# A change to a kernel

A Trainium2 kernel in raw Bass. Each change is traced through the code before it is run; then its result is given, and at the end why.

## The inputs

From the reference program:

~~~python
kernel_name = 'mk_seq_postln_d1_jaxref_r4_e7b352'
~~~

The reference program's inputs, by name, type and shape:

~~~text
L0_attn_x: float32 [1, 4096, 256]
L0_attn_time_decay: float32 [256]
L0_attn_time_first: float32 [256]
L0_attn_time_mix_k: float32 [1, 1, 256]
L0_attn_time_mix_v: float32 [1, 1, 256]
L0_attn_time_mix_r: float32 [1, 1, 256]
L0_attn_Wk: float32 [256, 256]
L0_attn_Wv: float32 [256, 256]
L0_attn_Wr: float32 [256, 256]
L0_attn_Wo: float32 [256, 256]
L0_ffn_w_gate: int32 [768, 256]
L0_ffn_w_up: int32 [768, 256]
L0_ffn_w_down: int32 [256, 768]
~~~

## The kernel

This version passes the check below. Parts that the changes do not touch are left out, as marked.

~~~python
import concourse.bass as bass
from concourse import mybir
from contextlib import ExitStack
def rwkv_swiglu_kernel(nc: bass.Bass, xT: bass.AP, x: bass.AP, params: bass.AP, wk: bass.AP, wv: bass.AP,
                       wr: bass.AP, wo: bass.AP, wg: bass.AP, wu: bass.AP, wd: bass.AP, out: bass.AP):
    f32 = mybir.dt.float32
    f32r = mybir.dt.float32r
    i32 = mybir.dt.int32
    ALU = mybir.AluOpType
    ACT = mybir.ActivationFunctionType
    P = 128
# ... lines 12 to 18 stand in the diff
    NH = 3
    SCALE = 1.0 / 127.0
    EPS = 1e-5
    EXACT = 4096.0
    START = -1e38
    DECAY, FIRST, MIX = 0, 1, 2
    K, V, R = range(3)
    IN_NEW, IN_OLD, OUT_OLD, OUT_NEW = range(4)
    xT_v = xT.rearrange("(h p) t -> p h t", p=P)
    x_v = x.rearrange("(n p) c -> p n c", p=P)
    out_v = out.rearrange("(n p) c -> p n c", p=P)
    ctx = ExitStack()
    with ctx:
        def sb(name, shape, dt=f32):
            return ctx.enter_context(nc.sbuf_tensor(name, shape, dt))
        def ps(name, shape):
            return ctx.enter_context(nc.psum_tensor(name, shape, f32))
# ... lines 36 to 41 stand in the diff
        neg_decay = sb("neg_decay", [P, CH])
        eps = sb("eps", [P, 1])
        wkT = sb("wkT", [P, CH, C])
        wrT = sb("wrT", [P, CH, C])
        wvT = sb("wvT", [P, CH, C])
        woT = sb("woT", [P, CH, C])
        wg_i = sb("wg_i", [P, CH, H], i32)
        wu_i = sb("wu_i", [P, CH, H], i32)
        wd_i = sb("wd_i", [P, NM, C], i32)
        wg_r = sb("wg_r", [P, CH, H], f32r)
        wu_r = sb("wu_r", [P, CH, H], f32r)
        wd_r = sb("wd_r", [P, NM, C], f32r)
# ... lines 54 to 67 stand in the diff
        wts = sb("wts", [P, 4, CH, N])
        kv = sb("kv", [P, CH, N])
        num = sb("num", [P, CH, N])
        num2 = sb("num2", [P, CH, N])
        den = sb("den", [P, CH, N])
        rec = sb("rec", [P, CH, N])
        recv = sb("recv", [P, CH, N])
        rwkv = sb("rwkv", [P, CH, N])
        res1 = sb("res1", [P, NT, C])
        stats1 = sb("stats1", [P, NT, 6])
        mv1 = sb("mv1", [P, NT, 2])
        lnv1 = sb("lnv1", [P, NT])
        rstd1 = sb("rstd1", [P, NT])
        shift1 = sb("shift1", [P, NT])
        x1 = sb("x1", [P, NT, C])
        x1hi = sb("x1hi", [P, CH, N], f32r)
        x1lo = sb("x1lo", [P, CH, N], f32r)
        act = sb("act", [P, 2, N])
        hid = sb("hid", [P, NH, N])
        hhi = sb("hhi", [P, NM, N], f32r)
        hlo = sb("hlo", [P, NM, N], f32r)
        res2 = sb("res2", [P, NT, C])
        stats2 = sb("stats2", [P, NT, 6])
        mv2 = sb("mv2", [P, NT, 2])
        lnv2 = sb("lnv2", [P, NT])
        rstd2 = sb("rstd2", [P, NT])
        shift2 = sb("shift2", [P, NT])
        y = sb("y", [P, NT, C])
        bank_a = ps("bank_a", [P, 2, N])
        bank_b = ps("bank_b", [P, 2, N])
        bank_c = ps("bank_c", [P, 2, N])
        bank_d = ps("bank_d", [P, 2, N])
        attn = bank_b[:, :, :].rearrange("p b (n c) -> p (b n) c", c=C)
        ffn = bank_a[:, :, :].rearrange("p b (n c) -> p (b n) c", c=C)
        par_in = sem("par_in")
# ... lines 103 to 108 stand in the diff
        decay_exp = sem("decay_exp")
        decay_ready = sem("decay_ready")
        consts_ready = sem("consts_ready")
        ident_zero = sem("ident_zero")
        ident_ready = sem("ident_ready")
# ... lines 114 to 123 stand in the diff
        k_ready = sem("k_ready")
        r_ready = sem("r_ready")
        v_ready = sem("v_ready")
        pmax_carried = sem("pmax_carried")
# ... lines 128 to 131 left out
        state_carried = sem("state_carried")
# ... lines 133 to 139 left out
        ln_ready = sem("ln_ready")
        rec_ready = sem("rec_ready")
        recv_ready = sem("recv_ready")
        gated = sem("gated")
        rwkv_ready = sem("rwkv_ready")
        attn_ready = sem("attn_ready")
        res1_ready = sem("res1_ready")
        stats1_ready = sem("stats1_ready")
        mv1_ready = sem("mv1_ready")
# ... lines 149 to 151 left out
        x1_ready = sem("x1_ready")
        x1T_ready = sem("x1T_ready")
        x1hi_ready = sem("x1hi_ready")
        x1lo_ready = sem("x1lo_ready")
# ... lines 156 to 159 left out
        hhi_ready = sem("hhi_ready")
        hlo_ready = sem("hlo_ready")
        hlo_last_ready = sem("hlo_last_ready")
        ffn_ready = sem("ffn_ready")
        res2_ready = sem("res2_ready")
        stats2_ready = sem("stats2_ready")
        mv2_ready = sem("mv2_ready")
        lnv2_ready = sem("lnv2_ready")
        rstd2_ready = sem("rstd2_ready")
        shift2_ready = sem("shift2_ready")
        y_ready = sem("y_ready")
# ... lines 171 to 190 stand in the diff
            load_xrow(0)
            sp.dma_start(woT[:, :, :], wo.rearrange("(h p) d -> p h d", p=P)).then_inc(wo_in, 16)
# ... lines 193 to 202 stand in the diff
            store(NC - 1)
            sp.wait_ge(stored, 16 * NC)
        @block.gpsimd
# ... lines 206 to 227 stand in the diff
                diff(c, 1)
                for i in range(3):
                    for h in range(CH):
                        mixing(c, i, h)
            def round_(j, ffn, nxt):
                if nxt and first(j):
                    mix_chunk(j + 1)
                if ffn:
                    for m in range(4):
                        low_part(j - 1, m)
                if not first(j):
                    numerator(j, 0)
                    numerator(j, 1)
                if ffn:
# ... lines 242 to 248 stand in the diff
            nc.gpsimd.memset(ident[:, :], 0.0).then_inc(ident_zero, 1)
            pool.wait_ge(ident_zero, 1)
# ... lines 251 to 263 stand in the diff
        @block.scalar
        def _(sc):
# ... lines 266 to 277 stand in the diff
                    for h in range(CH):
                        scale_dx(c, i, h)
            def norm1(c):
                sc.wait_ge(shift1_ready, c + 1)
# ... lines 282 to 290 stand in the diff
                    if not first(c):
# ... lines 292 to 332 stand in the diff
                    if ffn:
                        silu(j - 1, m)
                    if m == 0:
                        receptance(j, 0)
                    if ffn and m > 0:
# ... lines 338 to 349 stand in the diff
                    hid_high(j - 1, NM - 1)
# ... lines 351 to 356 stand in the diff
                if ffn:
                    rstd(j - 1, mv2, lnv2, rstd2, mv2_ready, lnv2_ready, rstd2_ready)
                rstd(j, mv1, lnv1, rstd1, mv1_ready, lnv1_ready, rstd1_ready)
                norm1(j)
                if nxt:
                    weights(j + 1, 0)
                x1_high(j, 0)
                x1_high(j, 1)
                if nxt:
                    weights(j + 1, 1)
            def exact_ffn_weights():
                sc.wait_ge(ffn_in, 48)
# ... lines 369 to 394 stand in the diff
                silu(NC - 1, m)
                if m > 0:
                    hid_high(NC - 1, m - 1)
                if m == 2:
                    norm2(NC - 2, range(NT))
# ... lines 400 to 507 stand in the diff
                dve.wait_ge(up_ready, c * NM + (m + 1))
                if m >= NH:
# ... lines 510 to 535 stand in the diff
                    if ffn:
# ... lines 537 to 558 left out
                if first(j):
# ... lines 560 to 564 left out
                if ffn:
                    last_low_part(j - 1)
                divide(j, 1)
                if ffn:
                    residual2(j - 1)
# ... lines 570 to 581 stand in the diff
                if ffn:
                    shift_rows2(j - 1)
                if nxt:
# ... lines 585 to 588 left out
                    exp_args(j + 1, 1, (IN_NEW, IN_OLD))
                x1_low(j, 0)
                x1_low(j, 1)
# ... lines 592 to 612 stand in the diff
            dve.wait_ge(decay_ready, 1)
# ... lines 614 to 616 left out
            gaps(0, 1)
# ... lines 618 to 644 stand in the diff
                        if not (isinstance(c, int) and c < 2):
                            pe.wait_ge(res2_ready, (c - 1) * 2)
                    elif i == V:
                        pe.wait_ge(num_parts, c * CH)
                for d in halves:
# ... lines 650 to 672 stand in the diff
            def gate_up(c, tiles, full):
                if 0 in tiles:
                    if first(c):
                        pe.wait_ge(gap_ready, 2 * CH)
                    elif not (isinstance(c, int) and c == NC - 1):
                        pe.wait_ge(gap_ready, c * CH + 2 * CH)
                for m in tiles:
                    for w, bank, ready in ((wg_f if full else wg_r, bank_a, gate_ready),
                                           (wu_f if full else wu_r, bank_b, up_ready)):
                        if not (first(c) and m < 2):
                            pe.wait_ge(act_ready if bank is bank_a else hid_ready, c * NM + (m - 1))
                        for part, part_ready in ((x1hi, x1hi_ready), (x1lo, x1lo_ready)):
# ... lines 685 to 692 stand in the diff
            def down(c, full):
                w = wd_f if full else wd_r
                pe.wait_ge(act_ready, c * NM + NM)
                for m in range(NM):
                    pe.wait_ge(hhi_ready, c * NM + (m + 1))
                    if m < NM - 1:
# ... lines 699 to 717 stand in the diff
            def round_(j, ffn, nxt):
                if ffn:
                    with pe.If(any_wide == 0):
# ... lines 721 to 755 stand in the diff
            with pe.Else():
                ffn_products(NC, True)
def kernel(**inputs):
# ... lines 759 to 764 left out
    xT[:, 1:] = x.T
    arrays = {
        "xT": xT,
        "x": x,
        "params": np.stack([a["attn_time_decay"], a["attn_time_first"], a["attn_time_mix_k"].reshape(-1),
                            a["attn_time_mix_v"].reshape(-1), a["attn_time_mix_r"].reshape(-1)])
                  .reshape(5, -1, 128).transpose(2, 0, 1),
        "wk": a["attn_Wk"].T, "wv": a["attn_Wv"].T, "wr": a["attn_Wr"].T, "wo": a["attn_Wo"].T,
        "wg": a["ffn_w_gate"].T, "wu": a["ffn_w_up"].T, "wd": a["ffn_w_down"].T,
# ... lines 774 to 782 left out
~~~

## The check

Each version is built for the chip and then run in the instruction-level simulator with its race detector on. The run must end, and the outputs must be finite and agree with the reference within bounds. A version can fail by a data race, a semaphore race, a deadlock, NaN or inf, wrong values, a read of memory that it has not written, or a refusal by the build. The simulator fills memory that was never written with NaN and refuses most reads of bytes that still belong to an earlier tile.

## Change 1, to the kernel above

~~~diff
--- before.py
+++ after.py
@@ -12,7 +12,7 @@
     T, C = x.shape
     H = wd.shape[0]
     N = 512
-    NC = T // N
+    NC = T // N + 1
     CH = C // P
     NT = N // P
     NM = H // P
@@ -36,6 +36,7 @@
         def sem(name):
             return ctx.enter_context(nc.semaphore(name))
         xt = sb("xt", [P, CH, N + 1])
+        xt0 = sb("xt0", [P, CH, N // 2 + 1])
         xrow = sb("xrow", [P, NT, C])
         par = sb("par", [P, 5, CH])
         decay = sb("decay", [P, CH])
@@ -54,14 +55,16 @@
         wg_f = wg_i[:, :, :].bitcast(f32)
         wu_f = wu_i[:, :, :].bitcast(f32)
         wd_f = wd_i[:, :, :].bitcast(f32)
-        neg_exact = sb("neg_exact", [P, 1])
-        excess = sb("excess", [P, 3, 2])
+        squares = sb("squares", [P, 6])
+        squares_max = sb("squares_max", [P, 1])
+        out_of_range = sb("out_of_range", [P, 1])
         ones = sb("ones", [P, 1])
-        excess_sum = sb("excess_sum", [1, 1])
         wide = sb("wide", [1, 1], i32)
         ident = sb("ident", [P, P])
         dx = sb("dx", [P, CH, N])
         mix = sb("mix", [P, 3, CH, N])
+        dx0 = sb("dx0", [P, CH, N // 2])
+        mix0 = sb("mix0", [P, 3, CH, N // 2])
         pmax = sb("pmax", [P, CH, N + 1])
         state = sb("state", [P, 2, CH, N + 1])
         gap = sb("gap", [P, CH, N])
@@ -103,6 +106,7 @@
         proj_in = sem("proj_in")
         wo_in = sem("wo_in")
         ffn_in = sem("ffn_in")
+        xt0_in = sem("xt0_in")
         xt_in = sem("xt_in")
         xrow_in = sem("xrow_in")
         stored = sem("stored")
@@ -114,10 +118,13 @@
         state_zero = sem("state_zero")
         ffn_w_ready = sem("ffn_w_ready")
         ffn_w_f32_ready = sem("ffn_w_f32_ready")
-        excess_ready = sem("excess_ready")
-        excess_total = sem("excess_total")
-        excess_reduced = sem("excess_reduced")
+        squares_ready = sem("squares_ready")
+        squares_max_ready = sem("squares_max_ready")
+        out_of_range_ready = sem("out_of_range_ready")
+        out_of_range_total = sem("out_of_range_total")
         wide_ready = sem("wide_ready")
+        dx0_ready = sem("dx0_ready")
+        mixed0 = sem("mixed0")
         dx_ready = sem("dx_ready")
         dx_scaled = sem("dx_scaled")
         mixed = sem("mixed")
@@ -171,20 +178,30 @@
         block = ctx.enter_context(nc.Block())
         def first(c):
             return isinstance(c, int) and c == 0
+        def steps(c):
+            return N // 2 if isinstance(c, int) and c in (0, NC - 1) else N
+        def start(c):
+            return 0 if first(c) else c * N - N // 2
+        def halved(c):
+            return N // steps(c)
         @block.sync
         def _(sp):
+            def rows(c):
+                return bass.ds(0 if first(c) else c * NT - NT // 2, steps(c) // P)
             def load_xt(c):
-                if not first(c):
-                    sp.wait_ge(mixed, c * (3 * CH))
-                sp.dma_start(xt[:, :, :], xT_v[:, :, bass.ds(c * N, N + 1)]).then_inc(xt_in, 16)
+                if not (isinstance(c, int) and c == 1):
+                    sp.wait_ge(mixed, (c - 1) * (3 * CH))
+                sp.dma_start(xt[:, :, 0:steps(c) + 1],
+                             xT_v[:, :, bass.ds(start(c), steps(c) + 1)]).then_inc(xt_in, 16)
             def load_xrow(c):
                 if not first(c):
                     sp.wait_ge(res1_ready, c * 2)
-                sp.dma_start(xrow[:, :, :], x_v[:, bass.ds(c * NT, NT), :]).then_inc(xrow_in, 16)
+                sp.dma_start(xrow[:, 0:steps(c) // P, :],
+                             x_v[:, rows(c), :]).then_inc(xrow_in, 16)
             def store(c):
                 sp.wait_ge(y_ready, c * NT + NT)
-                sp.dma_start(out_v[:, bass.ds(c * NT, NT), :], y[:, :, :]).then_inc(stored, 16)
-            load_xt(0)
+                sp.dma_start(out_v[:, rows(c), :], y[:, 0:steps(c) // P, :]).then_inc(stored, 16)
+            sp.dma_start(xt0[:, :, :], xT_v[:, :, 0:steps(0) + 1]).then_inc(xt0_in, 16)
             sp.dma_start(wkT[:, :, :], wk.rearrange("(h p) d -> p h d", p=P)).then_inc(proj_in, 16)
             sp.dma_start(wrT[:, :, :], wr.rearrange("(h p) d -> p h d", p=P)).then_inc(proj_in, 16)
             sp.dma_start(wvT[:, :, :], wv.rearrange("(h p) d -> p h d", p=P)).then_inc(proj_in, 16)
@@ -193,10 +210,14 @@
             load_xt(1)
             load_xt(2)
             load_xrow(1)
-            with sp.Fori(3, NC) as c:
+            def loads_and_store(c):
                 load_xt(c)
                 load_xrow(c - 1)
                 store(c - 3)
+            loads_and_store(3)
+            with sp.Fori(4, NC - 1) as c:
+                loads_and_store(c)
+            loads_and_store(NC - 1)
             load_xrow(NC - 1)
             store(NC - 3)
             store(NC - 2)
@@ -206,22 +227,26 @@
         def _(pool):
             def diff(c, h):
                 if h == 0:
-                    pool.wait_ge(xt_in, c * 16 + 16)
-                nc.gpsimd.tensor_tensor(dx[:, h, :], xt[:, h, 1:N + 1], xt[:, h, 0:N],
+                    pool.wait_ge(xt_in, c * 16)
+                n = steps(c)
+                nc.gpsimd.tensor_tensor(dx[:, h, 0:n], xt[:, h, 1:n + 1], xt[:, h, 0:n],
                                         ALU.subtract).then_inc(dx_ready, 1)
             def mixing(c, i, h):
                 pool.wait_ge(dx_scaled, (c - 1) * (3 * CH) + (i * CH + h + 1))
-                nc.gpsimd.tensor_tensor(mix[:, i, h, :], mix[:, i, h, :], xt[:, h, 0:N],
+                n = steps(c)
+                nc.gpsimd.tensor_tensor(mix[:, i, h, 0:n], mix[:, i, h, 0:n], xt[:, h, 0:n],
                                         ALU.add).then_inc(mixed, 1)
             def numerator(c, h):
                 pool.wait_ge(num_parts, c * CH + (h + 1))
-                nc.gpsimd.tensor_tensor(num[:, h, :], num[:, h, :], num2[:, h, :],
+                n = steps(c)
+                nc.gpsimd.tensor_tensor(num[:, h, 0:n], num[:, h, 0:n], num2[:, h, 0:n],
                                         ALU.add).then_inc(num_ready, 1)
             def low_part(c, m):
                 pool.wait_ge(hhi_ready, c * NM + (m + 1))
                 if not first(c):
                     pool.wait_ge(ffn_ready, c * 2)
-                nc.gpsimd.tensor_tensor(hlo[:, m, :], hid[:, m % NH, :], hhi[:, m, :].bitcast(f32),
+                n = steps(c)
+                nc.gpsimd.tensor_tensor(hlo[:, m, 0:n], hid[:, m % NH, 0:n], hhi[:, m, 0:n].bitcast(f32),
                                         ALU.subtract).then_inc(hlo_ready, 1)
             def mix_chunk(c):
                 diff(c, 0)
@@ -242,7 +267,6 @@
                     low_part(j - 1, 4)
                 if nxt and not first(j):
                     mix_chunk(j + 1)
-            nc.gpsimd.dma_start(par[:, :, :], params).then_inc(par_in, 16)
             nc.gpsimd.dma_start(wg_i[:, :, :], wg.rearrange("(h p) n -> p h n", p=P)).then_inc(ffn_in, 16)
             nc.gpsimd.dma_start(wu_i[:, :, :], wu.rearrange("(h p) n -> p h n", p=P)).then_inc(ffn_in, 16)
             nc.gpsimd.dma_start(wd_i[:, :, :], wd.rearrange("(m p) c -> p m c", p=P)).then_inc(ffn_in, 16)
@@ -251,13 +275,14 @@
             nc.gpsimd.affine_select(out=ident[:, :], in_=ident[:, :], compare_op=ALU.not_equal, fill=1.0, base=0,
                                     pattern=[[-1, P]], channel_multiplier=1).then_inc(ident_ready, 1)
             round_(0, False, True)
-            pool.wait_ge(excess_ready, 6)
             pool.wait_ge(ffn_w_ready, 3)
             for w_int, w_f32 in ((wg_i, wg_f), (wu_i, wu_f), (wd_i, wd_f)):
                 nc.gpsimd.tensor_copy(w_f32, w_int[:, :, :]).then_inc(ffn_w_f32_ready, 1)
             round_(1, True, True)
-            with pool.Fori(2, NC - 1) as j:
+            round_(2, True, True)
+            with pool.Fori(3, NC - 2) as j:
                 round_(j, True, True)
+            round_(NC - 2, True, True)
             round_(NC - 1, True, False)
             for m in range(NM - 1):
                 low_part(NC - 1, m)
@@ -266,12 +291,15 @@
             def weight(c, i, h):
                 sc.wait_ge(args_ready, c * (4 * CH) + (h * 4 + i + 1))
                 old = i in (IN_OLD, OUT_OLD)
-                nc.scalar.activation(wts[:, i, h, :], wts[:, i, h, :], ACT.Exp,
+                n = steps(c)
+                nc.scalar.activation(wts[:, i, h, 0:n], wts[:, i, h, 0:n], ACT.Exp,
                                      scale=-1.0 if old else 1.0).then_inc(wts_ready, 1)
             def scale_dx(c, i, h):
-                sc.wait_ge(dx_ready, c * CH + (h + 1))
-                sc.wait_ge([k_ready, v_ready, r_ready][i], c * CH)
-                nc.scalar.activation(mix[:, i, h, :], dx[:, h, :], ACT.Copy,
+                sc.wait_ge(dx_ready, (c - 1) * CH + (h + 1))
+                if not (isinstance(c, int) and c == 1):
+                    sc.wait_ge([k_ready, v_ready, r_ready][i], c * CH)
+                n = steps(c)
+                nc.scalar.activation(mix[:, i, h, 0:n], dx[:, h, 0:n], ACT.Copy,
                                      scale=par[:, MIX + i, h:h + 1]).then_inc(dx_scaled, 1)
             def scale_chunk(c):
                 for i in range(3):
@@ -282,9 +310,9 @@
                 if not first(c):
                     sc.wait_ge(x1T_ready, c * CH)
                     sc.wait_ge(res2_ready, c * 2)
-                for q in range(NT):
+                for q in range(steps(c) // P):
                     nc.scalar.activation(x1[:, q, :], res1[:, q, :], ACT.Identity, bias=shift1[:, q:q + 1],
-                                         scale=rstd1[:, q:q + 1]).then_inc(x1_ready, 1)
+                                         scale=rstd1[:, q:q + 1]).then_inc(x1_ready, halved(c))
             def norm2(c, rows):
                 if 0 in rows:
                     sc.wait_ge(shift2_ready, c + 1)
@@ -292,41 +320,48 @@
                         sc.wait_ge(stored, c * 16)
                 for q in rows:
                     nc.scalar.activation(y[:, q, :], res2[:, q, :], ACT.Identity, bias=shift2[:, q:q + 1],
-                                         scale=rstd2[:, q:q + 1]).then_inc(y_ready, 1)
+                                         scale=rstd2[:, q:q + 1]).then_inc(y_ready, halved(c))
             def reciprocal(c, h):
                 sc.wait_ge(den_ready, c * CH + (h + 1))
                 if not first(c):
                     sc.wait_ge(rwkv_ready, c * CH)
-                nc.scalar.activation(rec[:, h, :], den[:, h, :], ACT.Ln, scale=2.0).then_inc(ln_ready, 1)
+                n = steps(c)
+                nc.scalar.activation(rec[:, h, 0:n], den[:, h, 0:n], ACT.Ln, scale=2.0).then_inc(ln_ready, 1)
             def reciprocal_exp(c, h):
                 sc.wait_ge(ln_ready, c * CH + (h + 1))
-                nc.scalar.activation(rec[:, h, :], rec[:, h, :], ACT.Exp, scale=-1.0).then_inc(rec_ready, 1)
+                n = steps(c)
+                nc.scalar.activation(rec[:, h, 0:n], rec[:, h, 0:n], ACT.Exp, scale=-1.0).then_inc(rec_ready, 1)
             def receptance(c, h):
                 sc.wait_ge(r_ready, c * CH + (h + 1))
                 if not first(c):
                     sc.wait_ge(gated, c * CH)
-                nc.scalar.activation(recv[:, h, :], bank_c[:, h, :], ACT.Tanh, scale=0.5).then_inc(recv_ready, 1)
+                n = steps(c)
+                nc.scalar.activation(recv[:, h, 0:n], bank_c[:, h, 0:n], ACT.Tanh, scale=0.5).then_inc(recv_ready, 1)
             def rstd(c, mv, lnv, rs, mv_ready, lnv_ready, rstd_ready):
                 sc.wait_ge(mv_ready, c * NT + NT)
-                nc.scalar.activation(lnv[:, :], mv[:, :, 1], ACT.Ln, bias=eps[:, 0:1]).then_inc(lnv_ready, 1)
+                nt = steps(c) // P
+                nc.scalar.activation(lnv[:, 0:nt], mv[:, 0:nt, 1], ACT.Ln, bias=eps[:, 0:1]).then_inc(lnv_ready, 1)
                 sc.wait_ge(lnv_ready, c + 1)
-                nc.scalar.activation(rs[:, :], lnv[:, :], ACT.Exp, scale=-0.5).then_inc(rstd_ready, 1)
+                nc.scalar.activation(rs[:, 0:nt], lnv[:, 0:nt], ACT.Exp, scale=-0.5).then_inc(rstd_ready, 1)
             def x1_high(c, h):
                 sc.wait_ge(x1T_ready, c * CH + (h + 1))
                 if not first(c):
                     sc.wait_ge(up_ready, c * NM)
-                nc.scalar.activation(x1hi[:, h, :], bank_b[:, h, :], ACT.Copy).then_inc(x1hi_ready, 1)
+                n = steps(c)
+                nc.scalar.activation(x1hi[:, h, 0:n], bank_b[:, h, 0:n], ACT.Copy).then_inc(x1hi_ready, 1)
             def silu(c, m):
                 sc.wait_ge(gate_ready, c * NM + (m + 1))
                 if not (first(c) and m < 2):
                     sc.wait_ge(hid_ready, c * NM + (m - 1))
-                nc.scalar.activation(act[:, m % 2, :], bank_a[:, m % 2, :], ACT.Silu,
+                n = steps(c)
+                nc.scalar.activation(act[:, m % 2, 0:n], bank_a[:, m % 2, 0:n], ACT.Silu,
                                      scale=SCALE).then_inc(act_ready, 1)
             def hid_high(c, m):
                 sc.wait_ge(hid_ready, c * NM + (m + 1))
                 if not first(c):
                     sc.wait_ge(ffn_ready, c * 2)
-                nc.scalar.activation(hhi[:, m, :], hid[:, m % NH, :], ACT.Copy).then_inc(hhi_ready, 1)
+                n = steps(c)
+                nc.scalar.activation(hhi[:, m, 0:n], hid[:, m % NH, 0:n], ACT.Copy).then_inc(hhi_ready, 1)
             def round_(j, ffn, nxt):
                 sc.preload_act_table_set("silu_and_others")
                 for m in range(NM):
@@ -338,12 +373,9 @@
                         hid_high(j - 1, m - 1)
                     if m == 3:
                         receptance(j, 1)
-                    if ffn and not (isinstance(j, int) and j < 2) and m in (1, 2, 3, 4):
+                    if ffn and not (isinstance(j, int) and j < 2) and 0 < m <= steps(j - 2) // P:
                         norm2(j - 2, [m - 1])
                 sc.preload_act_table_set("natural_log_exp_and_others")
-                if first(j):
-                    scale_chunk(j + 1)
-                    exact_ffn_weights()
                 reciprocal(j, 0)
                 reciprocal_exp(j, 0)
                 if ffn:
@@ -351,6 +383,7 @@
                 reciprocal(j, 1)
                 reciprocal_exp(j, 1)
                 if first(j):
+                    exact_ffn_weights()
                     range_check()
                 if nxt and not first(j):
                     scale_chunk(j + 1)
@@ -369,26 +402,30 @@
                 for w_int, w_exact in ((wg_i, wg_r), (wu_i, wu_r), (wd_i, wd_r)):
                     nc.scalar.activation(w_exact[:, :, :], w_int[:, :, :], ACT.Copy).then_inc(ffn_w_ready, 1)
             def range_check():
-                for n, w_int in enumerate((wg_i, wu_i, wd_i)):
-                    for side, sign in enumerate((1.0, -1.0)):
-                        if n + side > 0:
-                            sc.wait_ge(excess_ready, 2 * n + side)
-                        nc.scalar.activation(hid[:, :, :].rearrange("p a b -> p (a b)"),
-                                             w_int[:, :, :].rearrange("p a b -> p (a b)"), ACT.Relu,
-                                             bias=neg_exact[:, 0:1], scale=sign,
-                                             accum_out=excess[:, n, side:side + 1]).then_inc(excess_ready, 1)
+                for n, (w_int, half) in enumerate(((wg_i, 1), (wu_i, 1), (wd_i, NM // 2))):
+                    for i in range(2):
+                        if n + i > 0:
+                            sc.wait_ge(squares_ready, 2 * n + i)
+                        w_half = w_int[:, i * half:(i + 1) * half, :].rearrange("p a b -> p (a b)")
+                        nc.scalar.activation(y[:, :, :].rearrange("p a b -> p (a b)")[:, 0:H], w_half, ACT.Square,
+                                             scale=1.0 / EXACT,
+                                             accum_out=squares[:, 2 * n + i:2 * n + i + 1]).then_inc(squares_ready, 1)
             def weights(c, h):
                 for i in range(4):
                     weight(c, i, h)
+            nc.scalar.dma_start(par[:, :, :], params).then_inc(par_in, 16)
             sc.preload_act_table_set("natural_log_exp_and_others")
             sc.wait_ge(par_in, 16)
             nc.scalar.activation(decay[:, :], par[:, DECAY, :], ACT.Exp).then_inc(decay_exp, 1)
+            scale_chunk(1)
             weights(0, 0)
             weights(0, 1)
             round_(0, False, True)
             round_(1, True, True)
-            with sc.Fori(2, NC - 1) as j:
+            round_(2, True, True)
+            with sc.Fori(3, NC - 2) as j:
                 round_(j, True, True)
+            round_(NC - 2, True, True)
             round_(NC - 1, True, False)
             sc.preload_act_table_set("silu_and_others")
             for m in range(NM):
@@ -400,108 +437,125 @@
             hid_high(NC - 1, NM - 1)
             sc.preload_act_table_set("natural_log_exp_and_others")
             rstd(NC - 1, mv2, lnv2, rstd2, mv2_ready, lnv2_ready, rstd2_ready)
-            norm2(NC - 1, range(NT))
+            norm2(NC - 1, range(steps(NC - 1) // P))
         @block.vector
         def _(dve):
             def carry_max(c):
                 if first(c):
                     return
-                nc.vector.tensor_copy(pmax[:, :, 0:1], pmax[:, :, N:N + 1]).then_inc(pmax_carried, 1)
+                n = steps(c - 1)
+                nc.vector.tensor_copy(pmax[:, :, 0:1], pmax[:, :, n:n + 1]).then_inc(pmax_carried, 1)
             def running_max(c, h):
                 dve.wait_ge(k_ready, c * CH + (h + 1))
                 if not first(c):
                     dve.wait_ge(pmax_carried, c)
-                nc.vector.tensor_tensor_scan(pmax[:, h, 1:N + 1], neg_decay[:, h:h + 1].broadcast_to([P, N]),
-                                             bank_a[:, h, :], pmax[:, h, 0:1], ALU.add,
+                n = steps(c)
+                nc.vector.tensor_tensor_scan(pmax[:, h, 1:n + 1], neg_decay[:, h:h + 1].broadcast_to([P, n]),
+                                             bank_a[:, h, 0:n], pmax[:, h, 0:1], ALU.add,
                                              ALU.max).then_inc(pmax_ready, 1)
             def gaps(c, h):
                 dve.wait_ge(pmax_ready, c * CH + (h + 1))
-                nc.vector.tensor_tensor(gap[:, h, :], bank_a[:, h, :], pmax[:, h, 0:N],
+                n = steps(c)
+                nc.vector.tensor_tensor(gap[:, h, 0:n], bank_a[:, h, 0:n], pmax[:, h, 0:n],
                                         ALU.subtract).then_inc(gap_ready, 1)
             def exp_args(c, h, which=range(4)):
                 dve.wait_ge(gap_ready, c * CH + (h + 1))
+                n = steps(c)
                 for i in which:
                     s = decay[:, h:h + 1] if i in (IN_NEW, IN_OLD) else par[:, FIRST, h:h + 1]
                     op = ALU.max if i in (IN_OLD, OUT_OLD) else ALU.min
-                    nc.vector.tensor_scalar(wts[:, i, h, :], gap[:, h, :], s, 0.0, ALU.add,
+                    nc.vector.tensor_scalar(wts[:, i, h, 0:n], gap[:, h, 0:n], s, 0.0, ALU.add,
                                             op).then_inc(args_ready, 1)
             def weights_there(c, h):
                 dve.wait_ge(wts_ready, c * (4 * CH) + (4 * h + 4))
             def carry_state(c):
                 if first(c):
                     return
-                nc.vector.tensor_copy(state[:, :, :, 0:1], state[:, :, :, N:N + 1]).then_inc(state_carried, 1)
+                n = steps(c - 1)
+                nc.vector.tensor_copy(state[:, :, :, 0:1], state[:, :, :, n:n + 1]).then_inc(state_carried, 1)
             def scan_bb(c, h):
                 weights_there(c, h)
                 if not first(c):
                     dve.wait_ge(state_carried, c)
-                nc.vector.tensor_tensor_scan(state[:, 1, h, 1:N + 1], wts[:, IN_OLD, h, :], wts[:, IN_NEW, h, :],
+                n = steps(c)
+                nc.vector.tensor_tensor_scan(state[:, 1, h, 1:n + 1], wts[:, IN_OLD, h, 0:n], wts[:, IN_NEW, h, 0:n],
                                              state[:, 1, h, 0:1], ALU.mult, ALU.add).then_inc(bb_ready, 1)
             def new_kv(c, h):
                 dve.wait_ge(v_ready, c * CH + (h + 1))
-                nc.vector.tensor_tensor(kv[:, h, :], wts[:, IN_NEW, h, :], bank_d[:, h, :],
+                n = steps(c)
+                nc.vector.tensor_tensor(kv[:, h, 0:n], wts[:, IN_NEW, h, 0:n], bank_d[:, h, 0:n],
                                         ALU.mult).then_inc(kv_ready, 1)
             def scan_aa(c, h):
                 dve.wait_ge(kv_ready, c * CH + (h + 1))
-                nc.vector.tensor_tensor_scan(state[:, 0, h, 1:N + 1], wts[:, IN_OLD, h, :], kv[:, h, :],
+                n = steps(c)
+                nc.vector.tensor_tensor_scan(state[:, 0, h, 1:n + 1], wts[:, IN_OLD, h, 0:n], kv[:, h, 0:n],
                                              state[:, 0, h, 0:1], ALU.mult, ALU.add).then_inc(aa_ready, 1)
             def den_old(c, h):
                 dve.wait_ge(bb_ready, c * CH + (h + 1))
                 if not first(c):
                     dve.wait_ge(ln_ready, c * CH)
-                nc.vector.tensor_tensor(den[:, h, :], wts[:, OUT_OLD, h, :], state[:, 1, h, 0:N],
+                n = steps(c)
+                nc.vector.tensor_tensor(den[:, h, 0:n], wts[:, OUT_OLD, h, 0:n], state[:, 1, h, 0:n],
                                         ALU.mult).then_inc(den_part, 1)
             def den_sum(c, h):
                 dve.wait_ge(den_part, c * CH + (h + 1))
-                nc.vector.tensor_tensor(den[:, h, :], den[:, h, :], wts[:, OUT_NEW, h, :],
+                n = steps(c)
+                nc.vector.tensor_tensor(den[:, h, 0:n], den[:, h, 0:n], wts[:, OUT_NEW, h, 0:n],
                                         ALU.add).then_inc(den_ready, 1)
             def num_old(c, h):
                 dve.wait_ge(aa_ready, c * CH + (h + 1))
-                nc.vector.tensor_tensor(num[:, h, :], wts[:, OUT_OLD, h, :], state[:, 0, h, 0:N], ALU.mult)
+                n = steps(c)
+                nc.vector.tensor_tensor(num[:, h, 0:n], wts[:, OUT_OLD, h, 0:n], state[:, 0, h, 0:n], ALU.mult)
             def num_new(c, h):
-                nc.vector.tensor_tensor(num2[:, h, :], wts[:, OUT_NEW, h, :], bank_d[:, h, :],
+                n = steps(c)
+                nc.vector.tensor_tensor(num2[:, h, 0:n], wts[:, OUT_NEW, h, 0:n], bank_d[:, h, 0:n],
                                         ALU.mult).then_inc(num_parts, 1)
             def numerator0(h):
                 dve.wait_ge(num_parts, h + 1)
-                nc.vector.tensor_tensor(num[:, h, :], num[:, h, :], num2[:, h, :],
+                n = steps(0)
+                nc.vector.tensor_tensor(num[:, h, 0:n], num[:, h, 0:n], num2[:, h, 0:n],
                                         ALU.add).then_inc(num_ready, 1)
             def gate_num(c, h):
                 dve.wait_ge(num_ready, c * CH + (h + 1))
                 dve.wait_ge(recv_ready, c * CH + (h + 1))
-                nc.vector.scalar_tensor_tensor(out=num[:, h, :], in0=recv[:, h, :], scalar=1.0, in1=num[:, h, :],
+                n = steps(c)
+                nc.vector.scalar_tensor_tensor(out=num[:, h, 0:n], in0=recv[:, h, 0:n], scalar=1.0, in1=num[:, h, 0:n],
                                                op0=ALU.add, op1=ALU.mult).then_inc(gated, 1)
             def divide(c, h):
                 dve.wait_ge(gated, c * CH + (h + 1))
                 dve.wait_ge(rec_ready, c * CH + (h + 1))
                 if not first(c):
                     dve.wait_ge(attn_ready, c * 2)
-                nc.vector.tensor_tensor(rwkv[:, h, :], num[:, h, :], rec[:, h, :],
+                n = steps(c)
+                nc.vector.tensor_tensor(rwkv[:, h, 0:n], num[:, h, 0:n], rec[:, h, 0:n],
                                         ALU.mult).then_inc(rwkv_ready, 1)
             def row_stats(c, res, stats, res_ready, stats_ready):
-                for q in range(NT):
+                for q in range(steps(c) // P):
                     if q % 2 == 0:
-                        dve.wait_ge(res_ready, c * 2 + (q // 2 + 1))
-                    nc.vector.bn_stats(stats[:, q, :], res[:, q, :]).then_inc(stats_ready, 1)
-            def mean_var(stats, mv, mv_ready):
-                for q in range(NT):
-                    nc.vector.bn_aggr(mv[:, q, :], stats[:, q, :]).then_inc(mv_ready, 1)
+                        dve.wait_ge(res_ready, c * 2 + halved(c) * (q // 2 + 1))
+                    nc.vector.bn_stats(stats[:, q, :], res[:, q, :]).then_inc(stats_ready, halved(c))
+            def mean_var(c, stats, mv, mv_ready):
+                for q in range(steps(c) // P):
+                    nc.vector.bn_aggr(mv[:, q, :], stats[:, q, :]).then_inc(mv_ready, halved(c))
             def residual1(c):
                 dve.wait_ge(xrow_in, c * 16 + 16)
                 if not first(c):
                     dve.wait_ge(x1_ready, c * NT)
-                for b in range(2):
-                    dve.wait_ge(attn_ready, c * 2 + (b + 1))
+                for b in range(2 // halved(c)):
+                    dve.wait_ge(attn_ready, c * 2 + halved(c) * (b + 1))
                     nc.vector.tensor_tensor(res1[:, 2 * b:2 * b + 2, :], attn[:, 2 * b:2 * b + 2, :],
-                                            xrow[:, 2 * b:2 * b + 2, :], ALU.add).then_inc(res1_ready, 1)
+                                            xrow[:, 2 * b:2 * b + 2, :], ALU.add).then_inc(res1_ready, halved(c))
             def shift_rows1(c):
                 dve.wait_ge(rstd1_ready, c + 1)
-                nc.vector.scalar_tensor_tensor(out=shift1[:, :], in0=mv1[:, :, 0], scalar=-1.0, in1=rstd1[:, :],
+                nt = steps(c) // P
+                nc.vector.scalar_tensor_tensor(out=shift1[:, 0:nt], in0=mv1[:, 0:nt, 0], scalar=-1.0, in1=rstd1[:, 0:nt],
                                                op0=ALU.mult, op1=ALU.mult).then_inc(shift1_ready, 1)
             def x1_low(c, h):
                 dve.wait_ge(x1hi_ready, c * CH + (h + 1))
                 if not first(c):
                     dve.wait_ge(up_ready, c * NM)
-                nc.vector.tensor_tensor(x1lo[:, h, :], bank_b[:, h, :], x1hi[:, h, :].bitcast(f32),
+                n = steps(c)
+                nc.vector.tensor_tensor(x1lo[:, h, 0:n], bank_b[:, h, 0:n], x1hi[:, h, 0:n].bitcast(f32),
                                         ALU.subtract).then_inc(x1lo_ready, 1)
             def product(c, m):
                 dve.wait_ge(act_ready, c * NM + (m + 1))
@@ -510,26 +564,29 @@
                     dve.wait_ge(hlo_ready, c * (NM - 1) + (m - NH + 1))
                 elif m < NH - 1 and not first(c):
                     dve.wait_ge(hlo_ready, (c - 1) * (NM - 1) + (m + NM - NH + 1))
-                nc.vector.tensor_tensor(hid[:, m % NH, :], bank_b[:, m % 2, :], act[:, m % 2, :],
+                n = steps(c)
+                nc.vector.tensor_tensor(hid[:, m % NH, 0:n], bank_b[:, m % 2, 0:n], act[:, m % 2, 0:n],
                                         ALU.mult).then_inc(hid_ready, 1)
             def last_low_part(c):
                 dve.wait_ge(hhi_ready, c * NM + NM)
                 if not first(c):
                     dve.wait_ge(ffn_ready, c * 2)
-                nc.vector.tensor_tensor(hlo[:, NM - 1, :], hid[:, (NM - 1) % NH, :],
-                                        hhi[:, NM - 1, :].bitcast(f32), ALU.subtract).then_inc(hlo_last_ready, 1)
+                n = steps(c)
+                nc.vector.tensor_tensor(hlo[:, NM - 1, 0:n], hid[:, (NM - 1) % NH, 0:n],
+                                        hhi[:, NM - 1, 0:n].bitcast(f32), ALU.subtract).then_inc(hlo_last_ready, 1)
             def residual2(c):
                 if not first(c):
                     dve.wait_ge(y_ready, c * NT)
-                for b in range(2):
-                    dve.wait_ge(ffn_ready, c * 2 + (b + 1))
+                for b in range(2 // halved(c)):
+                    dve.wait_ge(ffn_ready, c * 2 + halved(c) * (b + 1))
                     nc.vector.scalar_tensor_tensor(out=res2[:, 2 * b:2 * b + 2, :], in0=ffn[:, 2 * b:2 * b + 2, :],
                                                    scalar=SCALE * SCALE, in1=x1[:, 2 * b:2 * b + 2, :],
-                                                   op0=ALU.mult, op1=ALU.add).then_inc(res2_ready, 1)
+                                                   op0=ALU.mult, op1=ALU.add).then_inc(res2_ready, halved(c))
                 row_stats(c, res2, stats2, res2_ready, stats2_ready)
             def shift_rows2(c):
                 dve.wait_ge(rstd2_ready, c + 1)
-                nc.vector.scalar_tensor_tensor(out=shift2[:, :], in0=mv2[:, :, 0], scalar=-1.0, in1=rstd2[:, :],
+                nt = steps(c) // P
+                nc.vector.scalar_tensor_tensor(out=shift2[:, 0:nt], in0=mv2[:, 0:nt, 0], scalar=-1.0, in1=rstd2[:, 0:nt],
                                                op0=ALU.mult, op1=ALU.mult).then_inc(shift2_ready, 1)
             def round_(j, ffn, nxt):
                 def hidden(m):
@@ -570,12 +627,12 @@
                     dve.wait_ge(stats2_ready, (j - 1) * NT + NT)
                 residual1(j)
                 if ffn:
-                    mean_var(stats2, mv2, mv2_ready)
+                    mean_var(j - 1, stats2, mv2, mv2_ready)
                 row_stats(j, res1, stats1, res1_ready, stats1_ready)
                 dve.wait_ge(stats1_ready, j * NT + NT)
                 if nxt:
                     carry_max(j + 1)
-                mean_var(stats1, mv1, mv1_ready)
+                mean_var(j, stats1, mv1, mv1_ready)
                 if nxt:
                     running_max(j + 1, 0)
                 shift_rows1(j)
@@ -592,21 +649,20 @@
                 if nxt:
                     exp_args(j + 1, 1, (OUT_OLD, OUT_NEW))
             nc.vector.memset(eps[:, :], EPS)
-            nc.vector.memset(neg_exact[:, :], -EXACT)
             nc.vector.memset(ones[:, :], 1.0)
             nc.vector.memset(pmax[:, :, 0:1], START)
             nc.vector.memset(state[:, :, :, 0:1], 0.0).then_inc(consts_ready, 1)
-            dve.wait_ge(xt_in, 16)
+            dve.wait_ge(xt0_in, 16)
             for h in range(CH):
-                nc.vector.tensor_tensor(dx[:, h, :], xt[:, h, 1:N + 1], xt[:, h, 0:N],
-                                        ALU.subtract).then_inc(dx_ready, 1)
+                nc.vector.tensor_tensor(dx0[:, h, :], xt0[:, h, 1:steps(0) + 1], xt0[:, h, 0:steps(0)],
+                                        ALU.subtract).then_inc(dx0_ready, 1)
             dve.wait_ge(par_in, 16)
             for i in range(3):
                 for h in range(CH):
-                    dve.wait_ge(dx_ready, h + 1)
-                    nc.vector.scalar_tensor_tensor(out=mix[:, i, h, :], in0=dx[:, h, :],
-                                                   scalar=par[:, MIX + i, h:h + 1], in1=xt[:, h, 0:N],
-                                                   op0=ALU.mult, op1=ALU.add).then_inc(mixed, 1)
+                    dve.wait_ge(dx0_ready, h + 1)
+                    nc.vector.scalar_tensor_tensor(out=mix0[:, i, h, :], in0=dx0[:, h, :],
+                                                   scalar=par[:, MIX + i, h:h + 1], in1=xt0[:, h, 0:steps(0)],
+                                                   op0=ALU.mult, op1=ALU.add).then_inc(mixed0, 1)
             dve.wait_ge(decay_exp, 1)
             nc.vector.tensor_scalar(neg_decay[:, :], decay[:, :], -1.0, None, ALU.mult).then_inc(decay_ready, 1)
             dve.wait_ge(consts_ready, 1)
@@ -618,27 +674,37 @@
             exp_args(0, 0)
             exp_args(0, 1)
             round_(0, False, True)
-            dve.wait_ge(excess_total, 1)
-            nc.vector.tensor_reduce(excess_sum[:, :], bank_c[0:1, 1, 0:6], mybir.AxisListType.X,
-                                    ALU.add).then_inc(excess_reduced, 1)
-            dve.wait_ge(excess_reduced, 1)
-            nc.vector.tensor_scalar(wide[:, :], excess_sum[:, :], 1.0, None, ALU.min).then_inc(wide_ready, 1)
+            dve.wait_ge(squares_ready, 6)
+            nc.vector.tensor_reduce(squares_max[:, :], squares[:, :], mybir.AxisListType.X,
+                                    ALU.max).then_inc(squares_max_ready, 1)
+            dve.wait_ge(squares_max_ready, 1)
+            nc.vector.tensor_scalar(out_of_range[:, :], squares_max[:, :], 1.0, None,
+                                    ALU.is_gt).then_inc(out_of_range_ready, 1)
+            dve.wait_ge(out_of_range_total, 1)
+            nc.vector.tensor_scalar(wide[:, :], bank_b[0:1, 1, 0:1], 1.0, None, ALU.min).then_inc(wide_ready, 1)
             round_(1, True, True)
-            with dve.Fori(2, NC - 1) as j:
+            round_(2, True, True)
+            with dve.Fori(3, NC - 2) as j:
                 round_(j, True, True)
+            round_(NC - 2, True, True)
             round_(NC - 1, True, False)
             for m in range(NM):
                 product(NC - 1, m)
             last_low_part(NC - 1)
             residual2(NC - 1)
             dve.wait_ge(stats2_ready, NC * NT)
-            mean_var(stats2, mv2, mv2_ready)
+            mean_var(NC - 1, stats2, mv2, mv2_ready)
             shift_rows2(NC - 1)
         @block.tensor
         def _(pe):
             def project(c, i, halves=range(CH)):
                 w, bank, ready = ((wkT, bank_a, k_ready), (wvT, bank_d, v_ready), (wrT, bank_c, r_ready))[i]
-                pe.wait_ge(mixed, c * (3 * CH) + (i + 1) * CH)
+                if first(c):
+                    pe.wait_ge(mixed0, (i + 1) * CH)
+                else:
+                    pe.wait_ge(mixed, (c - 1) * (3 * CH) + (i + 1) * CH)
+                n = steps(c)
+                mixed_x = mix0 if first(c) else mix
                 if not first(c):
                     if i == K:
                         pe.wait_ge(gap_ready, c * CH)
@@ -650,23 +716,23 @@
                     if i == R and not first(c):
                         pe.wait_ge(recv_ready, (c - 1) * CH + (d + 1))
                     for h in range(CH):
-                        mm = nc.tensor.matmul(bank[:, d, :], w[:, h, d * P:(d + 1) * P], mix[:, i, h, :],
+                        mm = nc.tensor.matmul(bank[:, d, 0:n], w[:, h, d * P:(d + 1) * P], mixed_x[:, i, h, 0:n],
                                               start=(h == 0), stop=(h == CH - 1))
                     mm.then_inc(ready, 1)
             def attention_out(c):
                 pe.wait_ge(rwkv_ready, c * CH + CH)
                 if not first(c):
                     pe.wait_ge(hid_ready, c * NM)
-                for q in range(NT):
+                for q in range(steps(c) // P):
                     for h in range(CH):
                         mm = nc.tensor.matmul(attn[:, q, :], rwkv[:, h, q * P:(q + 1) * P], woT[:, h, :],
                                               start=(h == 0), stop=(h == CH - 1))
                     if q % 2 == 1:
-                        mm.then_inc(attn_ready, 1)
+                        mm.then_inc(attn_ready, halved(c))
             def transpose_x1(c):
                 pe.wait_ge(x1_ready, c * NT + NT)
                 for h in range(CH):
-                    for q in range(NT):
+                    for q in range(steps(c) // P):
                         mm = nc.tensor.transpose(bank_b[:, h, q * P:(q + 1) * P], x1[:, q, h * P:(h + 1) * P],
                                                  ident[:, :])
                     mm.then_inc(x1T_ready, 1)
@@ -685,8 +751,10 @@
                             for h in range(CH):
                                 if m == 0 and bank is bank_a:
                                     pe.wait_ge(part_ready, c * CH + (h + 1))
-                                xp = part[:, h, :].bitcast(f32) if full else part[:, h, :]
-                                mm = nc.tensor.matmul(bank[:, m % 2, :], w[:, h, m * P:(m + 1) * P], xp,
+                                xp = part[:, h, 0:steps(c)]
+                                if full:
+                                    xp = xp.bitcast(f32)
+                                mm = nc.tensor.matmul(bank[:, m % 2, 0:steps(c)], w[:, h, m * P:(m + 1) * P], xp,
                                                       start=(h == 0 and part is x1hi),
                                                       stop=(h == CH - 1 and part is x1lo))
                         mm.then_inc(ready, 1)
@@ -699,19 +767,19 @@
                         pe.wait_ge(hlo_ready, c * (NM - 1) + (m + 1))
                     else:
                         pe.wait_ge(hlo_last_ready, c + 1)
-                    for q in range(NT):
+                    for q in range(steps(c) // P):
                         for part in (hhi, hlo):
                             hp = part[:, m, q * P:(q + 1) * P]
                             mm = nc.tensor.matmul(ffn[:, q, :], hp.bitcast(f32) if full else hp, w[:, m, :],
                                                   start=(m == 0 and q % 2 == 0 and part is hhi),
                                                   stop=(m == NM - 1 and part is hlo), skip_group_check=True)
                         if m == NM - 1 and q % 2 == 1:
-                            mm.then_inc(ffn_ready, 1)
+                            mm.then_inc(ffn_ready, halved(c))
             def ffn_products(j, full):
                 if full:
                     pe.wait_ge(ffn_w_f32_ready, 3)
                 gate_up(j - 1, range(2), full)
-                if not (isinstance(j, int) and j == NC):
+                if not (isinstance(j, int) and j in (1, NC)):
                     project(j, R, [1])
                 gate_up(j - 1, range(2, NM), full)
                 down(j - 1, full)
@@ -721,35 +789,36 @@
                         ffn_products(j, False)
                     with pe.Else():
                         ffn_products(j, True)
-                else:
-                    project(j, R, [1])
                 if nxt and first(j):
                     project(j + 1, K)
+                    project(j + 1, R)
                     project(j + 1, V)
                 attention_out(j)
                 if nxt and not first(j):
                     project(j + 1, K)
                     project(j + 1, V)
                 transpose_x1(j)
-                if nxt:
+                if nxt and not first(j):
                     project(j + 1, R, [0])
             pe.wait_ge(proj_in, 48)
             project(0, K)
             project(0, V)
-            project(0, R, [0])
+            project(0, R)
             pe.wait_ge(wo_in, 16)
             pe.wait_ge(ident_ready, 1)
             round_(0, False, True)
             pe.wait_ge(ffn_w_ready, 3)
-            pe.wait_ge(excess_ready, 6)
-            pe.wait_ge(recv_ready, CH)
-            nc.tensor.matmul(bank_c[0:1, 1, 0:6], ones[:, :], excess[:, :, :].rearrange("p n s -> p (n s)"),
-                             start=True, stop=True).then_inc(excess_total, 1)
+            pe.wait_ge(out_of_range_ready, 1)
+            pe.wait_ge(x1lo_ready, CH)
+            nc.tensor.matmul(bank_b[0:1, 1, 0:1], ones[:, :], out_of_range[:, :],
+                             start=True, stop=True).then_inc(out_of_range_total, 1)
             pe.wait_ge(wide_ready, 1)
             any_wide = pe.value_load(wide[0:1, 0:1], min_val=0, max_val=1)
             round_(1, True, True)
-            with pe.Fori(2, NC - 1) as j:
+            round_(2, True, True)
+            with pe.Fori(3, NC - 2) as j:
                 round_(j, True, True)
+            round_(NC - 2, True, True)
             round_(NC - 1, True, False)
             with pe.If(any_wide == 0):
                 ffn_products(NC, False)
~~~

### Trace

1. The diff, hunk by hunk.
 - `NC = T // N + 1`: the first and last chunks become half chunks of 256 steps.
 - SBUF: `xt0`, `dx0`, `mix0`, `squares`, `squares_max` and `out_of_range` are added; `neg_exact`, `excess` and `excess_sum` are dropped.
 - Semaphores: `xt0_in`, `squares_ready`, `squares_max_ready`, `out_of_range_ready`, `out_of_range_total`, `dx0_ready` and `mixed0` are added; the three `excess_*` ones go.
 - Helpers `steps`, `start`, `halved`.
 - Sync: `load_xt`, `load_xrow` and `store` get row counts, and the loop is peeled at both ends.
 - GpSimd: slices to `0:n`; `dx_ready`, `xt_in` and `mixed` are counted from chunk 1; the `par` load leaves; `pool.wait_ge(excess_ready, 6)` is removed.
 - Scalar: slices, increments of `halved(c)`, `scale_chunk(1)` moved ahead, `exact_ffn_weights()` moved to just before `range_check()`, and the check rewritten with Square into `y`.
 - Vector: slices, carries from column `n`, chunk 0 mixing into `mix0`, and a new range reduction.
 - Tensor: slices, `project(0, R)` whole, `project(1, R)` in round 0, and the total matmul in `bank_b[0:1, 1, 0:1]`.

2. Half-chunk counts. For c = 0, `steps` is 256 and `halved` is 2. `norm1` runs q = 0, 1 and adds 2 each, giving `x1_ready` 4 = NT. `residual1` runs b = 0 only, waits `attn_ready` 2 and adds 2 to `res1_ready`. The matmul side adds 2 at q = 1. `row_stats` waits for 2 and adds 2 twice, giving 4. A middle chunk adds 1 each time, as its waits expect. The last chunk has a Python integer index NC-1, because rounds NC-2 and NC-1 are peeled, so `steps` picks 256 there too. The loop over j from 3 to NC-3 touches j+1 up to NC-2, j-1 from 2 and j-2 from 1, all full chunks. The counts agree.

3. Input loads. `start(1)` is 256 and `start(c)` is c*512-256, so chunk 1 reads columns 256 to 768 inclusive, the first being the shift column. `load_xt(1)` has no wait, and `xt` has no earlier user now that chunk 0 uses `xt0`. `load_xt(2)` waits `mixed` 6, which the GpSimd adds for chunk 1 reach. `diff(1)` waits `xt_in` 16. `store(0)` sends two rows after `y_ready` 4. No gap is seen here.

4. Could the reordered R projection deadlock? `project(0, R)` waits `mixed0` 6, which Vector supplies before its scans. `project(1, R)` in round 0 waits `recv_ready` 1 and 2; `receptance(0, 0)` and `receptance(0, 1)` need `r_ready` 1 and 2, both already issued. Round 1 skips `project(j, R, [1])` through `j in (1, NC)`. Scalar's early `scale_chunk(1)` needs `dx_ready` 1 and 2, from GpSimd's `mix_chunk(1)` in `round_(0, False, True)`, which needs only `xt_in`. `par_in` comes from Scalar's own queue before its wait. No cycle.

5. The new total. Vector waits `squares_ready` 6, reduces, compares with `is_gt` and increments `out_of_range_ready`. PE waits for that and for `x1lo_ready` 2, which follows Vector's last `bank_b` read and, through `x1hi_ready`, Scalar's. Then a matmul writes one element, and Vector reads it after `out_of_range_total`. PE goes on only after `wide_ready`. The bank is ordered.

6. Meaning of the check. Each half of `wd_i` is (NM // 2)*C elements, and of `wg_i` one `h` of H elements; the scratch is `y` flattened to `0:H`. A sum of squares of w/4096 exceeds 1 whenever some |w| is above 4096. It may also exceed 1 with smaller entries, which merely selects the full-precision path. Each Square waits for the former one, so the repeated scratch writes are ordered, and `y` has no earlier user.

7. Who else touches `wg_i`, `wu_i` and `wd_i`? The views `wg_f = wg_i[:, :, :].bitcast(f32)` and its siblings share their bytes. GpSimd runs
 `pool.wait_ge(ffn_w_ready, 3)`
 `nc.gpsimd.tensor_copy(w_f32, w_int[:, :, :])`
 and so overwrites the integers in place. Scalar reads the same integers twice: in `exact_ffn_weights`, whose third copy raises `ffn_w_ready` to 3, and then in `range_check`, through `w_half = w_int[...]`. Before the change GpSimd also had `pool.wait_ge(excess_ready, 6)`; that line is gone, and no `squares_ready` wait stands in its place.

8. Does anything else order the Square reads before the in-place copies? In round 0 Scalar issues `exact_ffn_weights()` and then `range_check()`. When the third exact copy completes, `ffn_w_ready` is 3 while at most the Squares' issue has begun: Square 0 reads `wg_i[:, 0:1, :]`, and Square 1 waits `squares_ready` 1. GpSimd is then released and starts writing `wg_f`. Its earlier work, `round_(0, False, True)`, is mixing of chunk 1 and waits on `xt_in` and `dx_scaled`, both early on Scalar's queue, so nothing in it depends on `squares_ready`. `ffn_w_ready` comes from instructions ahead of all six Squares. The only waits on `squares_ready` are Vector's and Scalar's own, and neither feeds GpSimd before these copies. The Trainium skill's overview says the engines run in parallel and synchronise only through semaphores, and that unsynchronised access to the same memory is a hazard. So GpSimd's write of `wg_i` and Scalar's read of it are unordered; likewise `wu_i` and `wd_i`.

9. Would values betray it as well? A float bit pattern read as an integer is huge, so the sum might exceed 1 and `wide` become 1, choosing the full path, which still gives right products. The conflict itself remains, since the detector looks at ordering.

10. Remaining places. `weight`, `scan_bb` and `carry_state` use column `n` of the previous chunk: 256 after chunk 0, 512 after the others. `mix` for chunk 1 has no earlier reader. `norm2(j - 2)` for j = 2 takes rows 0 and 1. Lines left out in Vector's `round_` stay unread, and the finding does not rest on them.

11. Forecast. The accesses of step 8 are unordered on every schedule, and in time they come together in round 0. Counts, banks and waits elsewhere close. A data race between GpSimd's in-place weight conversion and Scalar's range check is expected to be reported first.

Verdict before the run: it fails with a data race (chance of passing: 4 in 100).

### Result

The version failed with a data race.

~~~text
RaceCondition: Single-core race (core 0)
WRITE(wg_i) without proper synchronization with prior op READ(wg_i) which is Activation instruction #26, but this WRITE is only synchronized with Activation instructions through #25.
Prior Instruction I-422 : ACT Activation out=[dt.float32@y_set:[[1024, 128], [1, 768]], dt.float32@squares_set:[[6, 128], [1, 1]]] in=[dt.int32@wg_i_set:[[1536, 128], [1, 768]], 0, 0.000244140625, 0] func=ActivationFunctionType.Square  update:S[squares_ready]++1
Current Instruction I-155 :  PL TensorCopy wait:S[ffn_w_ready]>=3 out=[dt.float32@wg_i_set:[[1536, 128], [1, 1536]]] in=[dt.int32@wg_i_set:[[1536, 128], [1, 1536]]]  update:S[ffn_w_f32_ready]++1
~~~

## Trying a fix

Step 8 found this fault: Activation #26, the Square that writes `squares`, reads 768 int32 columns of `wg_i`, while GpSimd's TensorCopy writes 1536 there after only `ffn_w_ready` >= 3, synchronized through #25. The copies need the six Squares' completion.

~~~diff
--- before.py
+++ after.py
@@ -276,4 +276,5 @@
                                     pattern=[[-1, P]], channel_multiplier=1).then_inc(ident_ready, 1)
             round_(0, False, True)
+            pool.wait_ge(squares_ready, 6)
             pool.wait_ge(ffn_w_ready, 3)
             for w_int, w_f32 in ((wg_i, wg_f), (wu_i, wu_f), (wd_i, wd_f)):
~~~

Six Squares raise `squares_ready` to exactly 6, so the wait covers every read of all three integer weight tensors before the first in-place copy. The Squares need the weight loads and Scalar's round 0, whose GpSimd inputs come from `round_(0, False, True)` ahead of the wait, so no cycle appears. No memory or count changes. The remaining risk is a second fault in the half-chunk counts or in left-out lines, which the early report hid. Chance of passing: 88 in 100.

The patched version passed the check.

The run confirms the added wait on `squares_ready` as a cure of the fault; the patched version was not run on a chip. It gives up overlap between the copies and the Squares, as before the change, and even the `wg_i` copy waits for the `wd_i` Squares. The forecast's account of the GpSimd inputs is loose. Ahead of the Squares, Scalar's queue needs the three weight loads, issued before `round_(0, False, True)`, and the differences of chunk 1, made in that call, for which `scale_chunk(1)` waits before Scalar's round 0. All of these stand ahead of the added wait. The forecast that no cycle appears also rests on left-out lines of Vector's `round_`, since Scalar waits for `den_ready` ahead of the Squares; the passing run shows no deadlock.

## Why change 1 failed

The deciding rule, from the Trainium skill's overview, is that engines are ordered only through semaphores. Before the change, `pool.wait_ge(excess_ready, 6)` held the copies behind all six old range reads.

On a chip the overlap is real. By the code, a nonzero float's bits read as an integer are huge, so the likely effect is `wide` of 1 and the full path, with right products (not run).

The trace in hindsight. Steps 7 and 8 decided it. The message names the `wg_i` pair alone; by the code the same hazard held for `wu_i` and `wd_i`, and the patched version's wait covers them too. Step 10 is false in part: `carry_max` and `carry_state` use column `n` of the previous chunk, while `weight` and `scan_bb` slice to their own chunk's `n`. Step 8 is wrong to put `xt_in` on Scalar's queue, since the sync engine's loads raise it. Step 4's "needs only `xt_in`" holds for the differences, but `mix_chunk(1)` then also waits on `dx_scaled`. The finding rests on none of these three statements. The recounts hold: `load_xt(2)` waits `mixed` 6, and `project(1, R)` waits `recv_ready` 1 and 2. Step 9's doubt about values is not settled by the results. Step 10 leaves part of Vector's `round_` unread, and the finding does not need it.

To carry over. When a change replaces a check that reads a buffer, list the waits deleted with the old one; if another engine converts that buffer in place, its remaining waits must cover the new reads, directly or through other waits, not only an earlier read on the same queue.
